# A change to a kernel

A Trainium2 kernel in Tile for eight cores. Each change is traced through the code before it is run; then its result is given, and at the end why.

## The inputs

From the reference program:

~~~python
kernel_name = 'mk_adaln_d1_jaxref_r8_f9248b'
_drawn_inputs = setup_float32
def setup_float32(seed: int=0):
    np.random.seed(seed)
    _w = jnp.asarray
    def _L0_attn_setup():
        import jax, jax.numpy as jnp
        import numpy as np
        D_MODEL, D_QKV, N_HEADS = (128, 64, 16)
        key = jax.random.key(0)
        k_x, k_qkv, k_out = jax.random.split(key, 3)
        X = jax.random.normal(k_x, (2, 256, D_MODEL), dtype=jnp.float32)
        W_qkv = jax.random.normal(k_qkv, (D_MODEL, 3 * D_QKV * N_HEADS), dtype=jnp.float32) * D_MODEL ** (-0.5)
        W_out = jax.random.normal(k_out, (D_QKV * N_HEADS, D_MODEL), dtype=jnp.float32) * (D_QKV * N_HEADS) ** (-0.5)
        return {'X': X, 'W_qkv': W_qkv, 'W_out': W_out}
    _L0_attn_in = _L0_attn_setup()
    def _L0_ffn_setup():
        import jax, jax.numpy as jnp
        import numpy as np
        E = 8
        TOP_K = 2
        DIM = 128
        HID = 256
        key = jax.random.key(0)
        k1, k2, k3, k4, k5 = jax.random.split(key, 5)
        s = 0.02
        x = jax.random.normal(k1, (2, 256, DIM), dtype=jnp.float32)
        Wg = jax.random.normal(k2, (DIM, E), dtype=jnp.float32) * s
        W1 = jax.random.normal(k3, (E, DIM, HID), dtype=jnp.float32) * s
        W2 = jax.random.normal(k4, (E, DIM, HID), dtype=jnp.float32) * s
        W3 = jax.random.normal(k5, (E, HID, DIM), dtype=jnp.float32) * s
        return {'x': x, 'Wg': Wg, 'W1': W1, 'W2': W2, 'W3': W3}
    _L0_ffn_in = _L0_ffn_setup()
    _L0_c = _w((lambda *s: np.random.randn(*s).astype(np.float32) * 0.05)(1, 128))
    _L0_wmod = _w((lambda *s: np.random.randn(*s).astype(np.float32) * 0.05)(128, 6 * 128) * 128 ** (-0.5))
    _d = {'L0_attn_X': _L0_attn_in['X'], 'L0_attn_W_qkv': _L0_attn_in['W_qkv'], 'L0_attn_W_out': _L0_attn_in['W_out'], 'L0_ffn_Wg': _L0_ffn_in['Wg'], 'L0_ffn_W1': _L0_ffn_in['W1'], 'L0_ffn_W2': _L0_ffn_in['W2'], 'L0_ffn_W3': _L0_ffn_in['W3'], 'L0_c': _L0_c, 'L0_wmod': _L0_wmod}
    _x0 = _d['L0_attn_X']
    _d['L0_attn_X'] = jax.random.normal(jax.random.fold_in(jax.random.key(0), 1), (1, 2048, 128), dtype=_x0.dtype)
    del _x0
    return _d
def setup_float32(seed=0):
    import zlib
    import numpy as np
    out = dict(_drawn_inputs(seed))
    spreads = {}
    factors = {'L0_ffn_Wg': 8.0, 'L0_ffn_W1': 8.0, 'L0_ffn_W2': 8.0, 'L0_ffn_W3': 8.0}
    for name, (base, spread) in spreads.items():
        noise = np.random.default_rng([zlib.crc32(name.encode()), seed]).standard_normal(out[name].shape)
        drawn = base * np.exp(spread * noise) if base else spread * noise
        out[name] = jnp.asarray(drawn.astype(out[name].dtype))
    for name, factor in factors.items():
        out[name] = (out[name] * factor).astype(out[name].dtype)
    return out
def setup_inputs():
    return {k: jnp.asarray(v).astype(jnp.bfloat16) for k, v in setup_float32(0).items()}
~~~

## The kernel

This version passes the check below.

~~~python
from concourse import mybir, bass
from concourse.kernels.custom_comms.mesh import tile_mesh_allgather_device, tile_mesh_alltoall_device
F32 = mybir.dt.float32
BF16 = mybir.dt.bfloat16
U32 = mybir.dt.uint32
AF = mybir.ActivationFunctionType
ALU = mybir.AluOpType
ET = mybir.EngineType
GROUPS = [list(range(8))]
NB = 4
T = 64
def input_shard_spec():
    return {"L0_attn_W_qkv": (None, ("core_a", "core_b", "hbm"))}
def kernel(tc, ins, outs):
    nc = tc.nc
    x, wqkv, wout = ins["L0_attn_X"], ins["L0_attn_W_qkv"], ins["L0_attn_W_out"]
    wg, w1, w2, w3 = ins["L0_ffn_Wg"], ins["L0_ffn_W1"], ins["L0_ffn_W2"], ins["L0_ffn_W3"]
    c, wmod = ins["L0_c"], ins["L0_wmod"]
    out = outs[0]
    pid = nc.sync.partition_id()
    xv = x[:].rearrange("b (p t) d -> p (b t) d", t=16)
    xh = x[:].rearrange("b (h p t) d -> (b h) p t d", h=2, t=16)
    outv = out[:].rearrange("b (p t) d -> p (b t) d", t=16)
    with tc.sbuf_pool(name="cst", bufs=1) as cst, \
         tc.sbuf_pool(name="wrk", bufs=2) as wrk, \
         tc.sbuf_pool(name="pp", bufs=4) as pp, \
         tc.psum_pool(name="pss", bufs=2) as pss, \
         tc.psum_pool(name="pso", bufs=1) as pso, \
         tc.psum_pool(name="psm", bufs=2) as psm, \
         tc.manual_schedule(engines={ET.PE, ET.Activation, ET.DVE, ET.SP}):
        x_sb = cst.tile([128, 16, 128], BF16, name="x_sb")
        w_sb = cst.tile([128, 384], BF16, name="w_sb")
        c_col = cst.tile([128, 1], BF16, name="c_col")
        wm_sb = cst.tile([128, 768], BF16, name="wm_sb")
        wo_sb = cst.tile([128, 8, 128], BF16, name="wo_sb")
        wg_sb = cst.tile([128, 8], BF16, name="wg_sb")
        w1_sb = cst.tile([128, 8, 256], BF16, name="w1_sb")
        w2_sb = cst.tile([128, 8, 256], BF16, name="w2_sb")
        w3_sb = cst.tile([128, 16, 128], BF16, name="w3_sb")
        xo_sb = cst.tile([T, NB, 128], BF16, name="xo_sb")
        nc.scalar.dma_start(out=c_col[:], in_=c[:].rearrange("a p -> p a"))
        nc.sync.dma_start(out=x_sb[:, 0:4, :], in_=xv[:, 0:4, :])
        nc.scalar.dma_start(out=wm_sb[:], in_=wmod[:, :])
        nc.sync.dma_start(out=x_sb[:, 4:8, :], in_=xv[:, 4:8, :])
        nc.scalar.dma_start(out=w_sb[:], in_=wqkv[:, :])
        nc.sync.dma_start(out=x_sb[:, 8:12, :], in_=xv[:, 8:12, :])
        nc.sync.dma_start(out=x_sb[:, 12:16, :], in_=xv[:, 12:16, :])
        nc.sync.dma_start(out=wo_sb[:], in_=wout[:, :].rearrange("(r p) d -> p r d", p=128))
        nc.sync.dma_start(out=w3_sb[:], in_=w3[:].rearrange("e (b p) d -> p (e b) d", p=128))
        nc.sync.dma_start(out=wg_sb[:], in_=wg[:, :])
        nc.sync.dma_start(out=w1_sb[:], in_=w1[:].rearrange("e d h -> d e h"))
        nc.sync.dma_start(out=w2_sb[:], in_=w2[:].rearrange("e d h -> d e h"))
        half, ti = pid // 4, pid % 4
        for b in range(NB):
            nc.sync.dma_start(out=xo_sb[:, b:b + 1, :],
                              in_=xh[bass.ds(half, 1), :, bass.ds(ti + 4 * b, 1), :].rearrange("h p t d -> (h p) t d"))
        ident_f = cst.tile([128, 128], F32, name="ident_f")
        ident = cst.tile([128, 128], BF16, name="ident")
        epsc = cst.tile([128, 1], F32, name="epsc")
        mhalf = cst.tile([128, 4], F32, name="mhalf")
        iota8 = cst.tile([128, 8], F32, name="iota8")
        v_aug = cst.tile([128, 16, 2, 65], BF16, name="v_aug")
        nc.gpsimd.memset(epsc[:], 1e-5)
        nc.gpsimd.memset(ident_f[:], 0.0)
        nc.gpsimd.affine_select(out=ident_f[:], in_=ident_f[:], compare_op=ALU.not_equal, fill=1.0,
                                base=0, pattern=[[-1, 128]], channel_multiplier=1)
        nc.gpsimd.tensor_copy(out=ident[:], in_=ident_f[:])
        nc.gpsimd.memset(mhalf[:], -0.5)
        nc.gpsimd.memset(v_aug[:, :, :, 64:65], 1.0)
        for e in range(8):
            nc.gpsimd.memset(iota8[:, e:e + 1], float(e))
        qT = cst.tile([128, 2048], BF16, name="qT")
        kT = cst.tile([128, 2048], BF16, name="kT")
        hT = cst.tile([128, 2048], BF16, name="hT")
        hn = cst.tile([128, 16, 128], BF16, name="hn")
        st = cst.tile([128, 16, 6], F32, name="st")
        mv = cst.tile([128, 16, 2], F32, name="mv")
        rs = cst.tile([128, 16], F32, name="rs")
        ve = cst.tile([128, 16], F32, name="ve")
        ec = cst.tile([128, 1], F32, name="ec")
        sc = cst.tile([128, 1], BF16, name="sc")
        modc = cst.tile([128, 6], F32, name="modc")
        opc = cst.tile([128, 6], F32, name="opc")
        sac = cst.tile([128, 1], BF16, name="sac")
        wq = cst.tile([128, 3, 128], BF16, name="wq")
        bqkv = cst.tile([128, 3], F32, name="bqkv")
        wraw = w_sb[:].rearrange("p (m t) -> p t m", t=3)
        def stats(t):
            nc.vector.bn_stats(out=st[:, t, :], in_=x_sb[:, t, :])
        def aggr(t):
            nc.vector.bn_aggr(out=mv[:, t, :], in_=st[:, t, :])
        def normalize(t, eng):
            eng.tensor_scalar(out=hn[:, t, :], in0=x_sb[:, t, :], scalar1=mv[:, t, 0:1], scalar2=rs[:, t:t + 1],
                              op0=ALU.subtract, op1=ALU.mult)
        def transposes(g):
            ps_t = psm.tile([128, 512], BF16, name="ps_t", tag="m")
            for i in range(4):
                nc.tensor.transpose(out=ps_t[:, i * 128:(i + 1) * 128], in_=hn[:, 4 * g + i, :], identity=ident[:])
            nc.vector.tensor_copy(out=hT[:, 512 * g:512 * g + 512], in_=ps_t[:])
        def proj(dst, t, g, pool=None, tag="m"):
            ps = psm.tile([128, 512], F32, name="ps_p", tag="m")
            nc.tensor.matmul(out=ps[:], lhsT=wq[:, t, :], rhs=hT[:, 512 * g:512 * g + 512], start=True, stop=True)
            return ps
        def proj_v(g):
            ps_v = psm.tile([128, 4, 128], F32, name="ps_v", tag="m")
            for i in range(4):
                nc.tensor.matmul(out=ps_v[:, i, :], lhsT=hT[:, (4 * g + i) * 128:(4 * g + i + 1) * 128], rhs=wq[:, 2, :], start=True, stop=True)
            nc.vector.tensor_copy(out=v_aug[:, 4 * g:4 * g + 4, :, 0:64], in_=ps_v[:].rearrange("p i (h d) -> p i h d", h=2))
        nc.scalar.preload_act_table_set("natural_log_exp_and_others")
        nc.scalar.activation(out=ec[:], in_=c_col[:], func=AF.Exp, scale=-1.0)
        for t in range(4):
            stats(t)
            if t:
                aggr(t - 1)
        nc.vector.tensor_scalar(out=ec[:], in0=ec[:], scalar1=1.0, scalar2=None, op0=ALU.add)
        aggr(3)
        nc.vector.reciprocal(out=ec[:], in_=ec[:])
        nc.scalar.activation(out=rs[:, 0:4], in_=mv[:, 0:4, 1], func=AF.Ln, bias=epsc[:])
        nc.scalar.activation(out=rs[:, 0:4], in_=rs[:, 0:4], func=AF.Exp, scale=-0.5)
        nc.scalar.preload_act_table_set("exp_and_others")
        nc.vector.tensor_tensor(out=sc[:], in0=ec[:], in1=c_col[:], op=ALU.mult)
        ps_mod = psm.tile([128, 512], F32, name="ps_mod", tag="m")
        for j in (1, 0, 2, 3, 4, 5):
            nc.tensor.matmul(out=ps_mod[:, j:j + 1], lhsT=wm_sb[:, j * 128:(j + 1) * 128], rhs=sc[:], start=True, stop=True)
        for t in range(4, 8):
            stats(t)
        nc.vector.tensor_copy(out=modc[:], in_=ps_mod[:, 0:6])
        nc.vector.tensor_scalar(out=opc[:], in0=ps_mod[:, 0:6], scalar1=1.0, scalar2=None, op0=ALU.add)
        nc.vector.tensor_copy(out=sac[:], in_=modc[:, 0:1])
        for t in range(4):
            normalize(t, nc.vector)
        nc.scalar.activation(out=wq[:], in_=wraw, func=AF.Copy, scale=opc[:, 1:2])
        transposes(0)
        ps_b = psm.tile([128, 512], F32, name="ps_b", tag="m")
        for t in range(3):
            nc.tensor.matmul(out=ps_b[:, t:t + 1], lhsT=wraw[:, t, :], rhs=sac[:], start=True, stop=True)
        nc.vector.tensor_copy(out=bqkv[:], in_=ps_b[:, 0:3])
        def k_evac(ps, g, parts=1):
            n = 512 // parts
            for j in range(parts):
                nc.vector.tensor_scalar(out=kT[:, 512 * g + j * n:512 * g + (j + 1) * n], in0=ps[:, j * n:(j + 1) * n],
                                        scalar1=bqkv[:, 1:2], scalar2=None, op0=ALU.add)
        ps_k = proj(kT, 1, 0)
        ps_q = proj(qT, 0, 0)
        k_evac(ps_k, 0, 2)
        nc.scalar.activation(out=qT[:, 0:512], in_=ps_q[:], func=AF.Identity, bias=bqkv[:, 0:1])
        def rstd_pool(g):
            ts = slice(4 * g, 4 * g + 4)
            nc.vector.tensor_scalar(out=ve[:, ts], in0=mv[:, ts, 1], scalar1=1e-5, scalar2=None, op0=ALU.add)
            nc.gpsimd.tensor_tensor(out=rs[:, ts], in0=ve[:, ts], in1=mhalf[:], op=ALU.pow)
        po = {}
        s_t = {}
        p_t = {}
        def emit_s(u):
            qb, kt = divmod(u, 16)
            s = pss.tile([128, 2, 512], F32, name="s", tag="s")
            s_t[u] = s
            for h in range(2):
                nc.tensor.matmul(out=s[:, h, :], lhsT=kT[64 * h:64 * h + 64, kt * 128:(kt + 1) * 128],
                                 rhs=qT[64 * h:64 * h + 64, qb * 512:qb * 512 + 512], start=True, stop=True)
        def emit_exp(u):
            p = pp.tile([128, 2, 512], BF16, name="p", tag="p")
            p_t[u] = p
            nc.scalar.activation(out=p[:], in_=s_t.pop(u)[:], func=AF.Exp, scale=0.125)
        def emit_pv(u):
            qb, kt = divmod(u, 16)
            if kt == 0:
                po[qb] = [pso.tile([128, 4, 65], F32, name=f"po{h}", tag=f"o{h}") for h in range(2)]
            p = p_t.pop(u)
            for h in range(2):
                for i in range(4):
                    nc.tensor.matmul(out=po[qb][h][:, i, :], lhsT=p[:, h, i * 128:(i + 1) * 128], rhs=v_aug[:, kt, h, :],
                                     start=(kt == 0 and i == 0), stop=(kt == 15), skip_group_check=True)
        rd = cst.tile([128, NB, 2, 4], F32, name="rd")
        def norm_block(qb):
            att = wrk.tile([128, 4, 2, 64], BF16, name="att", tag="att")
            for h in range(2):
                nc.vector.reciprocal(out=rd[:, qb, h, :], in_=po[qb][h][:, :, 64])
            for h in range(2):
                nc.vector.tensor_tensor(out=att[:, :, h, :], in0=po[qb][h][:, :, 0:64],
                                        in1=rd[:, qb, h, :].unsqueeze(2).to_broadcast([128, 4, 64]), op=ALU.mult)
            return att
        recvs, fins = {}, {}
        def send_block(qb, att):
            ps_t = psm.tile([128, 512], BF16, name="ps_at", tag="m")
            for i in range(4):
                nc.tensor.transpose(out=ps_t[:, i * 128:(i + 1) * 128], in_=att[:, i, :, :].rearrange("p h d -> p (h d)"), identity=ident[:])
            attT = cst.tile([128, 8, T], BF16, name=f"attT{qb}")
            nc.vector.tensor_scalar(out=attT[:].rearrange("p (h i) t -> p i h t", h=2), in0=ps_t[:].rearrange("p (i h t) -> p i h t", i=4, h=2),
                                    scalar1=bqkv[:, 2:3], scalar2=None, op0=ALU.add)
            recvs[qb] = cst.tile([128, 8, T], BF16, name=f"recv{qb}")
            tile_mesh_alltoall_device(tc, recvs[qb][:], attT[:], replica_groups=GROUPS)
        def post(qb, tail):
            recv = recvs[qb]
            ps_o = psm.tile([128, 512], F32, name="ps_wo", tag="m")
            for r in range(8):
                nc.tensor.matmul(out=ps_o[0:T, 0:128], lhsT=recv[:, r, :], rhs=wo[:, r, :], start=(r == 0), stop=(r == 7))
            x2 = wrk.tile([T, 128], F32, name="x2", tag="x2")
            nc.vector.tensor_tensor(out=x2[:], in0=ps_o[0:T, 0:128], in1=xo_sb[:, qb, :], op=ALU.add)
            st2 = wrk.tile([T, 6], F32, name="st2", tag="st2")
            mv2 = wrk.tile([T, 2], F32, name="mv2", tag="mv2")
            rs2 = wrk.tile([T, 2], F32, name="rs2", tag="rs2")
            nc.vector.bn_stats(out=st2[:], in_=x2[:])
            nc.vector.bn_aggr(out=mv2[:], in_=st2[:])
            nc.vector.tensor_scalar(out=rs2[:, 0:1], in0=mv2[:, 1:2], scalar1=1e-5, scalar2=None, op0=ALU.add)
            nc.gpsimd.tensor_tensor(out=rs2[:, 1:2], in0=rs2[:, 0:1], in1=mhalf[0:T, 0:1], op=ALU.pow)
            h2 = wrk.tile([T, 128], F32, name="h2", tag="h2")
            nc.vector.tensor_scalar(out=h2[:], in0=x2[:], scalar1=mv2[:, 0:1], scalar2=rs2[:, 1:2], op0=ALU.subtract, op1=ALU.mult)
            yield
            ps_h = psm.tile([128, 512], F32, name="ps_h", tag="m")
            nc.tensor.transpose(out=ps_h[:, 0:T], in_=h2[:], identity=ident_f[0:T, 0:T])
            h2f = wrk.tile([128, T], F32, name="h2f", tag="h2f")
            h2b = wrk.tile([128, T], BF16, name="h2b", tag="h2b")
            if tail:
                nc.scalar.activation(out=h2b[:], in_=ps_h[:, 0:T], func=AF.Identity, scale=opc[:, 4:5], bias=modc[:, 3:4])
            nc.vector.tensor_scalar(out=h2f[:], in0=ps_h[:, 0:T], scalar1=opc[:, 4:5], scalar2=modc[:, 3:4], op0=ALU.mult, op1=ALU.add)
            if not tail:
                nc.vector.tensor_copy(out=h2b[:], in_=h2f[:])
            yield
            def ffn_mm(ps, w, q):
                for e in range(4):
                    for j in range(2):
                        nc.tensor.matmul(out=ps[:, e, j, :], lhsT=w[:, 4 * q + e, j * 128:(j + 1) * 128], rhs=h2b[:], start=True, stop=True)
            def bank(name):
                return psm.tile([128, 4, 2, T], F32, name=name, tag="m")
            acts = wrk.tile([128, 8, 2, T], BF16, name="acts", tag="acts")
            if tail:
                s_h = pss.tile([128, 2, 512], F32, name="s_h", tag="s")
                s_g = pss.tile([128, 2, 512], F32, name="s_g", tag="s")
                hv = [s_h[:, q, :].rearrange("p (e j t) -> p e j t", e=4, j=2) for q in range(2)]
                gv = [s_g[:, q, :].rearrange("p (e j t) -> p e j t", e=4, j=2) for q in range(2)]
                ffn_mm(hv[0], w1_sb, 0)
            ps_l = psm.tile([128, 512], F32, name="ps_l", tag="m")
            nc.tensor.matmul(out=ps_l[0:T, 0:8], lhsT=h2f[:], rhs=wgf[:], start=True, stop=True)
            mx = wrk.tile([T, 8], F32, name="mx", tag="mx")
            ix = wrk.tile([T, 8], U32, name="ix", tag="ix")
            dd = wrk.tile([T, 2], F32, name="dd", tag="dd")
            oh = wrk.tile([T, 2, 8], F32, name="oh", tag="oh")
            wt = wrk.tile([T, 2], F32, name="wt", tag="wt")
            cw = wrk.tile([T, 8], F32, name="cw", tag="cw")
            lg = wrk.tile([T, 8], F32, name="lg", tag="lg")
            sc_w = 0.5 if tail else 0.25
            nc.vector.tensor_copy(out=lg[:], in_=ps_l[0:T, 0:8])
            nc.vector.max(out=mx[:], in_=lg[:])
            nc.vector.tensor_tensor(out=dd[:, 0:1], in0=mx[:, 0:1], in1=mx[:, 1:2], op=ALU.subtract)
            nc.vector.max_index(out=ix[:], in_max=mx[:], in_values=lg[:])
            if tail:
                hh = wrk.tile([128, 8, 2, T], BF16, name="hh", tag="hh")
                nc.scalar.activation(out=hh[:, 0:4], in_=hv[0], func=AF.Silu)
                ffn_mm(gv[0], w2_sb, 0)
                ffn_mm(hv[1], w1_sb, 1)
            nc.scalar.activation(out=dd[:, 1:2], in_=dd[:, 0:1], func=AF.Tanh, scale=0.5)
            for j in range(2):
                nc.vector.tensor_scalar(out=oh[:, j, :], in0=iota8[0:T, :], scalar1=ix[:, j:j + 1], scalar2=None, op0=ALU.is_equal)
            def weights():
                nc.vector.tensor_scalar(out=wt[:, 0:1], in0=dd[:, 1:2], scalar1=sc_w, scalar2=sc_w, op0=ALU.mult, op1=ALU.add)
                nc.vector.tensor_scalar(out=wt[:, 1:2], in0=dd[:, 1:2], scalar1=-sc_w, scalar2=sc_w, op0=ALU.mult, op1=ALU.add)
                nc.vector.tensor_scalar(out=cw[:], in0=oh[:, 0, :], scalar1=wt[:, 0:1], scalar2=None, op0=ALU.mult)
                nc.vector.scalar_tensor_tensor(out=cw[:], in0=oh[:, 1, :], scalar=wt[:, 1:2], in1=cw[:], op0=ALU.mult, op1=ALU.add)
            if tail:
                nc.scalar.activation(out=hh[:, 4:8], in_=hv[1], func=AF.Silu)
                nc.vector.tensor_tensor(out=acts[:, 0:4], in0=gv[0], in1=hh[:, 0:4], op=ALU.mult)
                ffn_mm(gv[1], w2_sb, 1)
                weights()
                nc.vector.tensor_tensor(out=acts[:, 4:8], in0=gv[1], in1=hh[:, 4:8], op=ALU.mult)
            else:
                weights()
                yield
                for q in range(2):
                    ph = bank("ps_hh")
                    ffn_mm(ph, w1_sb, q)
                    yield
                    th = wrk.tile([128, 4, 2, T], BF16, name="th", tag="th")
                    nc.scalar.activation(out=th[:], in_=ph[:], func=AF.Tanh, scale=0.5)
                    hm = wrk.tile([128, 4, 2, T], BF16, name="hm", tag="hm")
                    nc.vector.scalar_tensor_tensor(out=hm[:], in0=th[:], scalar=1.0, in1=ph[:], op0=ALU.add, op1=ALU.mult)
                    pg = bank("ps_gg")
                    ffn_mm(pg, w2_sb, q)
                    nc.vector.tensor_tensor(out=acts[:, 4 * q:4 * q + 4], in0=pg[:], in1=hm[:], op=ALU.mult)
                    yield
            acc = x2
            res = wrk.tile([T, 128], BF16, name="res", tag="res")
            for q in range(2):
                ps_y = psm.tile([128, 4, 128], F32, name="ps_y", tag="m")
                for e in range(4):
                    for j in range(2):
                        nc.tensor.matmul(out=ps_y[0:T, e, :], lhsT=acts[:, 4 * q + e, j, :], rhs=w3g[:, 2 * (4 * q + e) + j, :], start=(j == 0), stop=(j == 1))
                for e in range(4):
                    last = q == 1 and e == 3
                    nxt = res if last else wrk.tile([T, 128], F32, name="acc", tag="acc")
                    nc.vector.scalar_tensor_tensor(out=nxt[:], in0=ps_y[0:T, e, :], scalar=cw[:, 4 * q + e:4 * q + e + 1], in1=acc[:], op0=ALU.mult, op1=ALU.add)
                    acc = nxt
                if q == 0 and not tail:
                    yield
            fin = cst.tile([T, 8, 128], BF16, name=f"fin{qb}")
            tile_mesh_allgather_device(tc, fin[:], res[:], "R p f -> S p R f", replica_groups=GROUPS)
            fins[qb] = fin
        def store(qb):
            for hf in range(2):
                nc.sync.dma_start(out=outv[64 * hf:64 * hf + 64, 4 * qb:4 * qb + 4, :], in_=fins[qb][:, 4 * hf:4 * hf + 4, :])
        emit_s(0)
        emit_s(1)
        proj_v(0)
        def group(g):
            if g == 1:
                for t in range(4, 8):
                    aggr(t)
            else:
                for t in range(4 * g, 4 * g + 4):
                    stats(t)
                for t in range(4 * g, 4 * g + 4):
                    aggr(t)
            rstd_pool(g)
            yield
            for t in range(4 * g, 4 * g + 4):
                normalize(t, nc.vector)
            transposes(g)
            yield
            k_evac(proj(kT, 1, g), g)
            yield
            proj_v(g)
            yield
        gab = cst.tile([128, 2, 128], F32, name="gab")
        wo = cst.tile([128, 8, 128], BF16, name="wo")
        w3g = cst.tile([128, 16, 128], BF16, name="w3g")
        wgf = cst.tile([128, 8], F32, name="wgf")
        def q_rest(g):
            ps = proj(qT, 0, g)
            nc.vector.tensor_scalar(out=qT[:, 512 * g:512 * g + 512], in0=ps[:], scalar1=bqkv[:, 0:1], scalar2=None, op0=ALU.add)
        def gates():
            scb = cst.tile([128, 128], BF16, name="scb")
            gsg = cst.tile([128, 2, 128], F32, name="gsg")
            glo = cst.tile([128, 2, 128], F32, name="glo")
            nc.vector.tensor_copy(out=scb[:], in_=sc[:].to_broadcast([128, 128]))
            ps_g = psm.tile([128, 2, 128], F32, name="ps_g", tag="m")
            nc.tensor.matmul(out=ps_g[:, 0, :], lhsT=scb[:], rhs=wm_sb[:, 256:384], start=True, stop=True)
            nc.tensor.matmul(out=ps_g[:, 1, :], lhsT=scb[:], rhs=wm_sb[:, 640:768], start=True, stop=True)
            nc.vector.tensor_copy(out=gsg[:], in_=ps_g[:])
            nc.vector.tensor_scalar(out=gab[:], in0=gsg[:], scalar1=0.25, scalar2=None, op0=ALU.max)
            nc.vector.scalar_tensor_tensor(out=gab[:], in0=gsg[:], scalar=0.0, in1=gab[:], op0=ALU.is_ge, op1=ALU.mult)
            nc.vector.tensor_scalar(out=glo[:], in0=gsg[:], scalar1=-0.25, scalar2=None, op0=ALU.min)
            nc.vector.scalar_tensor_tensor(out=glo[:], in0=gsg[:], scalar=0.0, in1=glo[:], op0=ALU.is_lt, op1=ALU.mult)
            nc.vector.tensor_tensor(out=gab[:], in0=gab[:], in1=glo[:], op=ALU.add)
            nc.gpsimd.tensor_tensor(out=wo[:], in0=wo_sb[:], in1=gab[:, 0:1, :].to_broadcast([128, 8, 128]), op=ALU.mult)
            nc.gpsimd.tensor_tensor(out=w3g[:], in0=w3_sb[:], in1=gab[:, 1:2, :].to_broadcast([128, 16, 128]), op=ALU.mult)
            nc.vector.tensor_copy(out=wgf[:], in_=wg_sb[:])
        g1 = group(1)
        next(g1)
        next(g1)
        next(g1)
        next(g1)
        from collections import defaultdict
        todo = defaultdict(list)
        g2, g3 = group(2), group(3)
        for i in range(4):
            todo[i].append(lambda: next(g2))
            todo[4 + i].append(lambda: next(g3))
        todo[9].append(lambda: q_rest(1))
        todo[10].append(gates)
        todo[12].append(lambda: q_rest(2))
        todo[20].append(lambda: q_rest(3))
        N = 16 * NB
        atts = {}
        posts = {}
        def step(b):
            next(posts[b], None)
        for b in range(NB - 1):
            base = 16 * (b + 1)
            todo[base + 1].insert(0, lambda b=b: send_block(b, atts[b]))
            for off in (6, 9, 10, 11, 12, 12, 13, 13, 14, 14):
                todo[base + off].append(lambda b=b: step(b))
            if b:
                todo[base + 2].append(lambda b=b: store(b - 1))
        for u in range(N):
            emit_exp(u)
            if u + 2 < N:
                emit_s(u + 2)
            emit_pv(u)
            if u % 16 == 15:
                atts[u // 16] = norm_block(u // 16)
                b = u // 16
            if u % 16 == 5 and u > 16:
                posts[u // 16 - 1] = post(u // 16 - 1, False)
            for f in todo[u]:
                f()
        store(NB - 2)
        nc.scalar.preload_act_table_set("silu_and_others")
        send_block(NB - 1, atts[NB - 1])
        for _ in post(NB - 1, True):
            pass
        store(NB - 1)
~~~

## The check

Each version is built for the chip and then run in the instruction-level simulator with its race detector on. The run must end, and the outputs must be finite and agree with the reference within bounds. A version can fail by a data race, a semaphore race, a deadlock, NaN or inf, wrong values, a read of memory that it has not written, or a refusal by the build. The simulator fills memory that was never written with NaN and refuses most reads of bytes that still belong to an earlier tile. Tile gives a tile its slot at its first write; tiles of one tag take their slots in the order in which the code first writes them, while other ready work may be reordered; a deadlock over slots is found when the kernel is built.

## Change 1, to the kernel above

~~~diff
--- before.py
+++ after.py
@@ -9,6 +9,7 @@
 GROUPS = [list(range(8))]
 NB = 4
 T = 64
+TAIL_WARM = (20, 20)
 def input_shard_spec():
     return {"L0_attn_W_qkv": (None, ("core_a", "core_b", "hbm"))}
 def kernel(tc, ins, outs):
@@ -41,10 +42,9 @@
         nc.scalar.dma_start(out=c_col[:], in_=c[:].rearrange("a p -> p a"))
         nc.sync.dma_start(out=x_sb[:, 0:4, :], in_=xv[:, 0:4, :])
         nc.scalar.dma_start(out=wm_sb[:], in_=wmod[:, :])
-        nc.sync.dma_start(out=x_sb[:, 4:8, :], in_=xv[:, 4:8, :])
-        nc.scalar.dma_start(out=w_sb[:], in_=wqkv[:, :])
-        nc.sync.dma_start(out=x_sb[:, 8:12, :], in_=xv[:, 8:12, :])
-        nc.sync.dma_start(out=x_sb[:, 12:16, :], in_=xv[:, 12:16, :])
+        nc.sync.dma_start(out=w_sb[:], in_=wqkv[:, :])
+        for g in range(1, 4):
+            nc.sync.dma_start(out=x_sb[:, 4 * g:4 * g + 4, :], in_=xv[:, 4 * g:4 * g + 4, :])
         nc.sync.dma_start(out=wo_sb[:], in_=wout[:, :].rearrange("(r p) d -> p r d", p=128))
         nc.sync.dma_start(out=w3_sb[:], in_=w3[:].rearrange("e (b p) d -> p (e b) d", p=128))
         nc.sync.dma_start(out=wg_sb[:], in_=wg[:, :])
@@ -69,6 +69,16 @@
         nc.gpsimd.memset(v_aug[:, :, :, 64:65], 1.0)
         for e in range(8):
             nc.gpsimd.memset(iota8[:, e:e + 1], float(e))
+        sg = cst.tile([T, 2, 2], F32, name="sg")
+        hf = cst.tile([T, 2, 2], F32, name="hf")
+        for j, s in ((0, 0.25), (1, 0.5)):
+            nc.gpsimd.memset(sg[:, j, 0:1], s)
+            nc.gpsimd.memset(sg[:, j, 1:2], -s)
+            nc.gpsimd.memset(hf[:, j, :], s)
+        ones = cst.tile([T, 128], BF16, name="ones")
+        nc.gpsimd.memset(ones[:], 1.0)
+        warm = cst.tile([128, 128], BF16, name="warm")
+        nc.vector.memset(warm[:], 0.0)
         qT = cst.tile([128, 2048], BF16, name="qT")
         kT = cst.tile([128, 2048], BF16, name="kT")
         hT = cst.tile([128, 2048], BF16, name="hT")
@@ -106,48 +116,58 @@
             for i in range(4):
                 nc.tensor.matmul(out=ps_v[:, i, :], lhsT=hT[:, (4 * g + i) * 128:(4 * g + i + 1) * 128], rhs=wq[:, 2, :], start=True, stop=True)
             nc.vector.tensor_copy(out=v_aug[:, 4 * g:4 * g + 4, :, 0:64], in_=ps_v[:].rearrange("p i (h d) -> p i h d", h=2))
-        nc.scalar.preload_act_table_set("natural_log_exp_and_others")
-        nc.scalar.activation(out=ec[:], in_=c_col[:], func=AF.Exp, scale=-1.0)
-        for t in range(4):
-            stats(t)
-            if t:
-                aggr(t - 1)
-        nc.vector.tensor_scalar(out=ec[:], in0=ec[:], scalar1=1.0, scalar2=None, op0=ALU.add)
-        aggr(3)
-        nc.vector.reciprocal(out=ec[:], in_=ec[:])
-        nc.scalar.activation(out=rs[:, 0:4], in_=mv[:, 0:4, 1], func=AF.Ln, bias=epsc[:])
-        nc.scalar.activation(out=rs[:, 0:4], in_=rs[:, 0:4], func=AF.Exp, scale=-0.5)
-        nc.scalar.preload_act_table_set("exp_and_others")
-        nc.vector.tensor_tensor(out=sc[:], in0=ec[:], in1=c_col[:], op=ALU.mult)
-        ps_mod = psm.tile([128, 512], F32, name="ps_mod", tag="m")
-        for j in (1, 0, 2, 3, 4, 5):
-            nc.tensor.matmul(out=ps_mod[:, j:j + 1], lhsT=wm_sb[:, j * 128:(j + 1) * 128], rhs=sc[:], start=True, stop=True)
-        for t in range(4, 8):
-            stats(t)
-        nc.vector.tensor_copy(out=modc[:], in_=ps_mod[:, 0:6])
-        nc.vector.tensor_scalar(out=opc[:], in0=ps_mod[:, 0:6], scalar1=1.0, scalar2=None, op0=ALU.add)
-        nc.vector.tensor_copy(out=sac[:], in_=modc[:, 0:1])
-        for t in range(4):
-            normalize(t, nc.vector)
-        nc.scalar.activation(out=wq[:], in_=wraw, func=AF.Copy, scale=opc[:, 1:2])
-        transposes(0)
-        ps_b = psm.tile([128, 512], F32, name="ps_b", tag="m")
-        for t in range(3):
-            nc.tensor.matmul(out=ps_b[:, t:t + 1], lhsT=wraw[:, t, :], rhs=sac[:], start=True, stop=True)
-        nc.vector.tensor_copy(out=bqkv[:], in_=ps_b[:, 0:3])
-        def k_evac(ps, g, parts=1):
-            n = 512 // parts
-            for j in range(parts):
-                nc.vector.tensor_scalar(out=kT[:, 512 * g + j * n:512 * g + (j + 1) * n], in0=ps[:, j * n:(j + 1) * n],
+        ps_w = pss.tile([128, 2, 512], F32, name="ps_w", tag="s")
+        def keep_warm(n):
+            for _ in range(n):
+                nc.tensor.matmul(out=ps_w[:, 0, 0:128], lhsT=warm[:], rhs=warm[:], start=True, stop=True)
+        def k_evac(ps, g, cuts=(0, 512)):
+            for lo, hi in zip(cuts, cuts[1:]):
+                nc.vector.tensor_scalar(out=kT[:, 512 * g + lo:512 * g + hi], in0=ps[:, lo:hi],
                                         scalar1=bqkv[:, 1:2], scalar2=None, op0=ALU.add)
-        ps_k = proj(kT, 1, 0)
-        ps_q = proj(qT, 0, 0)
-        k_evac(ps_k, 0, 2)
-        nc.scalar.activation(out=qT[:, 0:512], in_=ps_q[:], func=AF.Identity, bias=bqkv[:, 0:1])
         def rstd_pool(g):
             ts = slice(4 * g, 4 * g + 4)
             nc.vector.tensor_scalar(out=ve[:, ts], in0=mv[:, ts, 1], scalar1=1e-5, scalar2=None, op0=ALU.add)
             nc.gpsimd.tensor_tensor(out=rs[:, ts], in0=ve[:, ts], in1=mhalf[:], op=ALU.pow)
+            for t in range(4 * g, 4 * g + 4):
+                normalize(t, nc.gpsimd)
+        def group_stats(g):
+            for t in range(4 * g, 4 * g + 4):
+                stats(t)
+                if t > 4 * g:
+                    aggr(t - 1)
+            aggr(4 * g + 3)
+        nc.scalar.preload_act_table_set("natural_log_exp_and_others")
+        nc.scalar.activation(out=ec[:], in_=c_col[:], func=AF.Exp, scale=-1.0)
+        keep_warm(22)
+        group_stats(0)
+        nc.vector.tensor_scalar(out=ec[:], in0=ec[:], scalar1=1.0, scalar2=None, op0=ALU.add)
+        nc.vector.tensor_tensor(out=sc[:], in0=c_col[:], in1=ec[:], op=ALU.divide)
+        nc.scalar.activation(out=rs[:, 0:4], in_=mv[:, 0:4, 1], func=AF.Ln, bias=epsc[:])
+        nc.scalar.activation(out=rs[:, 0:4], in_=rs[:, 0:4], func=AF.Exp, scale=-0.5)
+        nc.scalar.preload_act_table_set("exp_and_others")
+        ps_mod = psm.tile([128, 512], F32, name="ps_mod", tag="m")
+        for j in (1, 0, 2, 3, 4, 5):
+            nc.tensor.matmul(out=ps_mod[:, j:j + 1], lhsT=wm_sb[:, j * 128:(j + 1) * 128], rhs=sc[:], start=True, stop=True)
+        nc.vector.tensor_scalar(out=opc[:], in0=ps_mod[:, 0:6], scalar1=1.0, scalar2=None, op0=ALU.add)
+        nc.vector.tensor_copy(out=sac[:], in_=ps_mod[:, 0:1])
+        nc.gpsimd.tensor_scalar(out=wq[:, 0:2, :], in0=wraw[:, 0:2, :], scalar1=opc[:, 1:2], scalar2=None, op0=ALU.mult)
+        for t in range(4):
+            normalize(t, nc.vector)
+        nc.vector.tensor_copy(out=modc[:], in_=ps_mod[:, 0:6])
+        keep_warm(4)
+        ps_b = psm.tile([128, 512], F32, name="ps_b", tag="m")
+        for t in range(3):
+            nc.tensor.matmul(out=ps_b[:, t:t + 1], lhsT=wraw[:, t, :], rhs=sac[:], start=True, stop=True)
+        nc.gpsimd.tensor_scalar(out=wq[:, 2, :], in0=wraw[:, 2, :], scalar1=opc[:, 1:2], scalar2=None, op0=ALU.mult)
+        transposes(0)
+        nc.vector.tensor_copy(out=bqkv[:], in_=ps_b[:, 0:3])
+        keep_warm(6)
+        group_stats(1)
+        rstd_pool(1)
+        ps_q = proj(qT, 0, 0)
+        ps_k = proj(kT, 1, 0)
+        nc.scalar.activation(out=qT[:, 0:512], in_=ps_q[:], func=AF.Identity, bias=bqkv[:, 0:1])
+        k_evac(ps_k, 0, (0, 128, 512))
         po = {}
         s_t = {}
         p_t = {}
@@ -190,7 +210,7 @@
                                     scalar1=bqkv[:, 2:3], scalar2=None, op0=ALU.add)
             recvs[qb] = cst.tile([128, 8, T], BF16, name=f"recv{qb}")
             tile_mesh_alltoall_device(tc, recvs[qb][:], attT[:], replica_groups=GROUPS)
-        def post(qb, tail):
+        def ln2(qb):
             recv = recvs[qb]
             ps_o = psm.tile([128, 512], F32, name="ps_wo", tag="m")
             for r in range(8):
@@ -206,124 +226,128 @@
             nc.gpsimd.tensor_tensor(out=rs2[:, 1:2], in0=rs2[:, 0:1], in1=mhalf[0:T, 0:1], op=ALU.pow)
             h2 = wrk.tile([T, 128], F32, name="h2", tag="h2")
             nc.vector.tensor_scalar(out=h2[:], in0=x2[:], scalar1=mv2[:, 0:1], scalar2=rs2[:, 1:2], op0=ALU.subtract, op1=ALU.mult)
-            yield
-            ps_h = psm.tile([128, 512], F32, name="ps_h", tag="m")
-            nc.tensor.transpose(out=ps_h[:, 0:T], in_=h2[:], identity=ident_f[0:T, 0:T])
-            h2f = wrk.tile([128, T], F32, name="h2f", tag="h2f")
-            h2b = wrk.tile([128, T], BF16, name="h2b", tag="h2b")
-            if tail:
-                nc.scalar.activation(out=h2b[:], in_=ps_h[:, 0:T], func=AF.Identity, scale=opc[:, 4:5], bias=modc[:, 3:4])
-            nc.vector.tensor_scalar(out=h2f[:], in0=ps_h[:, 0:T], scalar1=opc[:, 4:5], scalar2=modc[:, 3:4], op0=ALU.mult, op1=ALU.add)
-            if not tail:
-                nc.vector.tensor_copy(out=h2b[:], in_=h2f[:])
-            yield
-            def ffn_mm(ps, w, q):
-                for e in range(4):
-                    for j in range(2):
-                        nc.tensor.matmul(out=ps[:, e, j, :], lhsT=w[:, 4 * q + e, j * 128:(j + 1) * 128], rhs=h2b[:], start=True, stop=True)
-            def bank(name):
-                return psm.tile([128, 4, 2, T], F32, name=name, tag="m")
-            acts = wrk.tile([128, 8, 2, T], BF16, name="acts", tag="acts")
-            if tail:
-                s_h = pss.tile([128, 2, 512], F32, name="s_h", tag="s")
-                s_g = pss.tile([128, 2, 512], F32, name="s_g", tag="s")
-                hv = [s_h[:, q, :].rearrange("p (e j t) -> p e j t", e=4, j=2) for q in range(2)]
-                gv = [s_g[:, q, :].rearrange("p (e j t) -> p e j t", e=4, j=2) for q in range(2)]
-                ffn_mm(hv[0], w1_sb, 0)
+            return x2, h2
+        def ffn_mm(ps, w, q, h2b):
+            for e in range(4):
+                for j in range(2):
+                    nc.tensor.matmul(out=ps[:, e, j, :], lhsT=w[:, 4 * q + e, j * 128:(j + 1) * 128], rhs=h2b[:], start=True, stop=True)
+        def top2(h2f):
             ps_l = psm.tile([128, 512], F32, name="ps_l", tag="m")
             nc.tensor.matmul(out=ps_l[0:T, 0:8], lhsT=h2f[:], rhs=wgf[:], start=True, stop=True)
+            lg = wrk.tile([T, 8], F32, name="lg", tag="lg")
             mx = wrk.tile([T, 8], F32, name="mx", tag="mx")
             ix = wrk.tile([T, 8], U32, name="ix", tag="ix")
             dd = wrk.tile([T, 2], F32, name="dd", tag="dd")
-            oh = wrk.tile([T, 2, 8], F32, name="oh", tag="oh")
-            wt = wrk.tile([T, 2], F32, name="wt", tag="wt")
-            cw = wrk.tile([T, 8], F32, name="cw", tag="cw")
-            lg = wrk.tile([T, 8], F32, name="lg", tag="lg")
-            sc_w = 0.5 if tail else 0.25
             nc.vector.tensor_copy(out=lg[:], in_=ps_l[0:T, 0:8])
             nc.vector.max(out=mx[:], in_=lg[:])
             nc.vector.tensor_tensor(out=dd[:, 0:1], in0=mx[:, 0:1], in1=mx[:, 1:2], op=ALU.subtract)
             nc.vector.max_index(out=ix[:], in_max=mx[:], in_values=lg[:])
-            if tail:
-                hh = wrk.tile([128, 8, 2, T], BF16, name="hh", tag="hh")
-                nc.scalar.activation(out=hh[:, 0:4], in_=hv[0], func=AF.Silu)
-                ffn_mm(gv[0], w2_sb, 0)
-                ffn_mm(hv[1], w1_sb, 1)
+            return ix, dd
+        def combine(ix, dd, kind):
+            wt = wrk.tile([T, 2], F32, name="wt", tag="wt")
+            c0 = wrk.tile([T, 2, 8], F32, name="c0", tag="c0")
+            cw = wrk.tile([T, 8], BF16, name="cw", tag="cw")
+            dg = wrk.tile([T, T, 8], BF16, name="dg", tag="dg")
+            nc.vector.scalar_tensor_tensor(out=wt[:], in0=sg[:, kind, :], scalar=dd[:, 1:2], in1=hf[:, kind, :], op0=ALU.mult, op1=ALU.add)
+            for j in range(2):
+                nc.vector.tensor_scalar(out=c0[:, j, :], in0=iota8[0:T, :], scalar1=ix[:, j:j + 1], scalar2=wt[:, j:j + 1], op0=ALU.is_equal, op1=ALU.mult)
+            nc.vector.tensor_tensor(out=cw[:], in0=c0[:, 0, :], in1=c0[:, 1, :], op=ALU.add)
+            nc.vector.tensor_tensor(out=dg[:], in0=id8[:], in1=cw[:].unsqueeze(1).to_broadcast([T, T, 8]), op=ALU.mult)
+            return dg
+        def spread(dg):
+            ps_c = psm.tile([128, T, 8], F32, name="ps_c", tag="m")
+            nc.tensor.matmul(out=ps_c[:].rearrange("p t e -> p (t e)"), lhsT=ones[:], rhs=dg[:].rearrange("p t e -> p (t e)"), start=True, stop=True)
+            return ps_c
+        def weigh(acts, ps_c, q):
+            nc.vector.tensor_tensor(out=acts[:, 4 * q:4 * q + 4], in0=acts[:, 4 * q:4 * q + 4],
+                                    in1=ps_c[:, :, 4 * q:4 * q + 4].rearrange("p t e -> p e t").unsqueeze(2).to_broadcast([128, 4, 2, T]), op=ALU.mult)
+        def finish(qb, x2, acts):
+            ps_y = psm.tile([128, 512], F32, name="ps_y", tag="m")
+            for k in range(16):
+                nc.tensor.matmul(out=ps_y[0:T, 0:128], lhsT=acts[:, k // 2, k % 2, :], rhs=w3g[:, k, :], start=(k == 0), stop=(k == 15))
+            res = wrk.tile([T, 128], BF16, name="res", tag="res")
+            nc.vector.tensor_tensor(out=res[:], in0=ps_y[0:T, 0:128], in1=x2[:], op=ALU.add)
+            fins[qb] = cst.tile([T, 8, 128], BF16, name=f"fin{qb}")
+            tile_mesh_allgather_device(tc, fins[qb][:], res[:], "R p f -> S p R f", replica_groups=GROUPS)
+        def h2_tiles():
+            return (wrk.tile([128, T], F32, name="h2f", tag="h2f"), wrk.tile([128, T], BF16, name="h2b", tag="h2b"),
+                    wrk.tile([128, 8, 2, T], BF16, name="acts", tag="acts"))
+        def post(qb):
+            x2, h2 = ln2(qb)
+            yield
+            h2f, h2b, acts = h2_tiles()
+            ps_h = psm.tile([128, 512], F32, name="ps_h", tag="m")
+            nc.tensor.transpose(out=ps_h[:, 0:T], in_=h2[:], identity=ident_f[0:T, 0:T])
+            nc.vector.tensor_scalar(out=h2f[:], in0=ps_h[:, 0:T], scalar1=opc[:, 4:5], scalar2=modc[:, 3:4], op0=ALU.mult, op1=ALU.add)
+            nc.vector.tensor_copy(out=h2b[:], in_=h2f[:])
+            yield
+            ix, dd = top2(h2f)
+            for q in range(2):
+                ph = psm.tile([128, 4, 2, T], F32, name="ps_hh", tag="m")
+                ffn_mm(ph, w1_sb, q, h2b)
+                yield
+                th = wrk.tile([128, 4, 2, T], BF16, name="th", tag="th")
+                hm = wrk.tile([128, 4, 2, T], BF16, name="hm", tag="hm")
+                nc.scalar.activation(out=th[:], in_=ph[:], func=AF.Tanh, scale=0.5)
+                if q == 0:
+                    nc.scalar.activation(out=dd[:, 1:2], in_=dd[:, 0:1], func=AF.Tanh, scale=0.5)
+                nc.vector.scalar_tensor_tensor(out=hm[:], in0=th[:], scalar=1.0, in1=ph[:], op0=ALU.add, op1=ALU.mult)
+                pg = psm.tile([128, 4, 2, T], F32, name="ps_gg", tag="m")
+                ffn_mm(pg, w2_sb, q, h2b)
+                nc.vector.tensor_tensor(out=acts[:, 4 * q:4 * q + 4], in0=pg[:], in1=hm[:], op=ALU.mult)
+                if q == 0:
+                    dg = combine(ix, dd, 0)
+                yield
+            ps_c = spread(dg)
+            for q in range(2):
+                weigh(acts, ps_c, q)
+            yield
+            finish(qb, x2, acts)
+        def post_tail(qb):
+            keep_warm(TAIL_WARM[0])
+            x2, h2 = ln2(qb)
+            keep_warm(TAIL_WARM[1])
+            h2f, h2b, acts = h2_tiles()
+            ps_h = psm.tile([128, 512], F32, name="ps_h", tag="m")
+            nc.tensor.transpose(out=ps_h[:, 0:T], in_=h2[:], identity=ident_f[0:T, 0:T])
+            ps_h2 = psm.tile([128, 512], F32, name="ps_h2", tag="m")
+            nc.tensor.transpose(out=ps_h2[:, 0:T], in_=h2[:], identity=ident_f[0:T, 0:T])
+            nc.vector.tensor_scalar(out=h2f[:], in0=ps_h[:, 0:T], scalar1=opc[:, 4:5], scalar2=modc[:, 3:4], op0=ALU.mult, op1=ALU.add)
+            nc.scalar.activation(out=h2b[:], in_=ps_h2[:, 0:T], func=AF.Identity, scale=opc[:, 4:5], bias=modc[:, 3:4])
+            s_h = pss.tile([128, 2, 512], F32, name="s_h", tag="s")
+            s_g = pss.tile([128, 2, 512], F32, name="s_g", tag="s")
+            hv = [s_h[:, q, :].rearrange("p (e j t) -> p e j t", e=4, j=2) for q in range(2)]
+            gv = [s_g[:, q, :].rearrange("p (e j t) -> p e j t", e=4, j=2) for q in range(2)]
+            ix, dd = top2(h2f)
+            ffn_mm(hv[0], w1_sb, 0, h2b)
+            ffn_mm(gv[0], w2_sb, 0, h2b)
+            ffn_mm(hv[1], w1_sb, 1, h2b)
+            ffn_mm(gv[1], w2_sb, 1, h2b)
+            hh = wrk.tile([128, 8, 2, T], BF16, name="hh", tag="hh")
+            nc.scalar.activation(out=hh[:, 0:4], in_=hv[0], func=AF.Silu)
             nc.scalar.activation(out=dd[:, 1:2], in_=dd[:, 0:1], func=AF.Tanh, scale=0.5)
-            for j in range(2):
-                nc.vector.tensor_scalar(out=oh[:, j, :], in0=iota8[0:T, :], scalar1=ix[:, j:j + 1], scalar2=None, op0=ALU.is_equal)
-            def weights():
-                nc.vector.tensor_scalar(out=wt[:, 0:1], in0=dd[:, 1:2], scalar1=sc_w, scalar2=sc_w, op0=ALU.mult, op1=ALU.add)
-                nc.vector.tensor_scalar(out=wt[:, 1:2], in0=dd[:, 1:2], scalar1=-sc_w, scalar2=sc_w, op0=ALU.mult, op1=ALU.add)
-                nc.vector.tensor_scalar(out=cw[:], in0=oh[:, 0, :], scalar1=wt[:, 0:1], scalar2=None, op0=ALU.mult)
-                nc.vector.scalar_tensor_tensor(out=cw[:], in0=oh[:, 1, :], scalar=wt[:, 1:2], in1=cw[:], op0=ALU.mult, op1=ALU.add)
-            if tail:
-                nc.scalar.activation(out=hh[:, 4:8], in_=hv[1], func=AF.Silu)
-                nc.vector.tensor_tensor(out=acts[:, 0:4], in0=gv[0], in1=hh[:, 0:4], op=ALU.mult)
-                ffn_mm(gv[1], w2_sb, 1)
-                weights()
-                nc.vector.tensor_tensor(out=acts[:, 4:8], in0=gv[1], in1=hh[:, 4:8], op=ALU.mult)
-            else:
-                weights()
-                yield
-                for q in range(2):
-                    ph = bank("ps_hh")
-                    ffn_mm(ph, w1_sb, q)
-                    yield
-                    th = wrk.tile([128, 4, 2, T], BF16, name="th", tag="th")
-                    nc.scalar.activation(out=th[:], in_=ph[:], func=AF.Tanh, scale=0.5)
-                    hm = wrk.tile([128, 4, 2, T], BF16, name="hm", tag="hm")
-                    nc.vector.scalar_tensor_tensor(out=hm[:], in0=th[:], scalar=1.0, in1=ph[:], op0=ALU.add, op1=ALU.mult)
-                    pg = bank("ps_gg")
-                    ffn_mm(pg, w2_sb, q)
-                    nc.vector.tensor_tensor(out=acts[:, 4 * q:4 * q + 4], in0=pg[:], in1=hm[:], op=ALU.mult)
-                    yield
-            acc = x2
-            res = wrk.tile([T, 128], BF16, name="res", tag="res")
+            nc.scalar.activation(out=hh[:, 4:8], in_=hv[1], func=AF.Silu)
+            dg = combine(ix, dd, 1)
+            ps_c = spread(dg)
             for q in range(2):
-                ps_y = psm.tile([128, 4, 128], F32, name="ps_y", tag="m")
-                for e in range(4):
-                    for j in range(2):
-                        nc.tensor.matmul(out=ps_y[0:T, e, :], lhsT=acts[:, 4 * q + e, j, :], rhs=w3g[:, 2 * (4 * q + e) + j, :], start=(j == 0), stop=(j == 1))
-                for e in range(4):
-                    last = q == 1 and e == 3
-                    nxt = res if last else wrk.tile([T, 128], F32, name="acc", tag="acc")
-                    nc.vector.scalar_tensor_tensor(out=nxt[:], in0=ps_y[0:T, e, :], scalar=cw[:, 4 * q + e:4 * q + e + 1], in1=acc[:], op0=ALU.mult, op1=ALU.add)
-                    acc = nxt
-                if q == 0 and not tail:
-                    yield
-            fin = cst.tile([T, 8, 128], BF16, name=f"fin{qb}")
-            tile_mesh_allgather_device(tc, fin[:], res[:], "R p f -> S p R f", replica_groups=GROUPS)
-            fins[qb] = fin
+                nc.vector.tensor_tensor(out=acts[:, 4 * q:4 * q + 4], in0=gv[q], in1=hh[:, 4 * q:4 * q + 4], op=ALU.mult)
+            for q in range(2):
+                weigh(acts, ps_c, q)
+            finish(qb, x2, acts)
         def store(qb):
-            for hf in range(2):
-                nc.sync.dma_start(out=outv[64 * hf:64 * hf + 64, 4 * qb:4 * qb + 4, :], in_=fins[qb][:, 4 * hf:4 * hf + 4, :])
+            nc.sync.dma_start(out=outv[:, 4 * qb:4 * qb + 4, :].rearrange("(h p) t d -> p h (t d)", h=2),
+                              in_=fins[qb][:].rearrange("p (h t) d -> p h (t d)", h=2))
         emit_s(0)
         emit_s(1)
         proj_v(0)
-        def group(g):
-            if g == 1:
-                for t in range(4, 8):
-                    aggr(t)
-            else:
-                for t in range(4 * g, 4 * g + 4):
-                    stats(t)
-                for t in range(4 * g, 4 * g + 4):
-                    aggr(t)
-            rstd_pool(g)
-            yield
-            for t in range(4 * g, 4 * g + 4):
-                normalize(t, nc.vector)
-            transposes(g)
-            yield
-            k_evac(proj(kT, 1, g), g)
-            yield
-            proj_v(g)
-            yield
+        group_stats(2)
+        rstd_pool(2)
+        transposes(1)
         gab = cst.tile([128, 2, 128], F32, name="gab")
         wo = cst.tile([128, 8, 128], BF16, name="wo")
         w3g = cst.tile([128, 16, 128], BF16, name="w3g")
         wgf = cst.tile([128, 8], F32, name="wgf")
+        id8 = cst.tile([T, T, 8], BF16, name="id8")
         def q_rest(g):
             ps = proj(qT, 0, g)
             nc.vector.tensor_scalar(out=qT[:, 512 * g:512 * g + 512], in0=ps[:], scalar1=bqkv[:, 0:1], scalar2=None, op0=ALU.add)
@@ -343,34 +367,42 @@
             nc.vector.tensor_tensor(out=gab[:], in0=gab[:], in1=glo[:], op=ALU.add)
             nc.gpsimd.tensor_tensor(out=wo[:], in0=wo_sb[:], in1=gab[:, 0:1, :].to_broadcast([128, 8, 128]), op=ALU.mult)
             nc.gpsimd.tensor_tensor(out=w3g[:], in0=w3_sb[:], in1=gab[:, 1:2, :].to_broadcast([128, 16, 128]), op=ALU.mult)
+            nc.gpsimd.tensor_copy(out=id8[:], in_=ident[0:T, 0:T].unsqueeze(2).to_broadcast([T, T, 8]))
             nc.vector.tensor_copy(out=wgf[:], in_=wg_sb[:])
-        g1 = group(1)
-        next(g1)
-        next(g1)
-        next(g1)
-        next(g1)
+        def stats_step(g):
+            group_stats(g)
+            rstd_pool(g)
+        def project(g):
+            k_evac(proj(kT, 1, g), g)
         from collections import defaultdict
         todo = defaultdict(list)
-        g2, g3 = group(2), group(3)
-        for i in range(4):
-            todo[i].append(lambda: next(g2))
-            todo[4 + i].append(lambda: next(g3))
-        todo[9].append(lambda: q_rest(1))
-        todo[10].append(gates)
-        todo[12].append(lambda: q_rest(2))
+        todo[0].append(lambda: project(1))
+        todo[1].append(lambda: proj_v(1))
+        todo[2].append(lambda: stats_step(3))
+        todo[3].append(lambda: transposes(2))
+        todo[4].append(lambda: project(2))
+        todo[5].append(lambda: proj_v(2))
+        todo[7].append(lambda: transposes(3))
+        todo[8].append(lambda: project(3))
+        todo[9].append(lambda: proj_v(3))
+        todo[10].append(lambda: q_rest(1))
+        todo[11].append(gates)
+        todo[13].append(lambda: q_rest(2))
         todo[20].append(lambda: q_rest(3))
         N = 16 * NB
         atts = {}
         posts = {}
         def step(b):
+            if b not in posts:
+                posts[b] = post(b)
             next(posts[b], None)
         for b in range(NB - 1):
             base = 16 * (b + 1)
-            todo[base + 1].insert(0, lambda b=b: send_block(b, atts[b]))
-            for off in (6, 9, 10, 11, 12, 12, 13, 13, 14, 14):
+            todo[base].append(lambda b=b: send_block(b, atts[b]))
+            for off in (5, 8, 10, 11, 12, 13, 13, 14):
                 todo[base + off].append(lambda b=b: step(b))
             if b:
-                todo[base + 2].append(lambda b=b: store(b - 1))
+                todo[base + 6].append(lambda b=b: store(b - 1))
         for u in range(N):
             emit_exp(u)
             if u + 2 < N:
@@ -378,14 +410,11 @@
             emit_pv(u)
             if u % 16 == 15:
                 atts[u // 16] = norm_block(u // 16)
-                b = u // 16
-            if u % 16 == 5 and u > 16:
-                posts[u // 16 - 1] = post(u // 16 - 1, False)
             for f in todo[u]:
                 f()
-        store(NB - 2)
+        ps_w = pss.tile([128, 2, 512], F32, name="ps_w2", tag="s")
         nc.scalar.preload_act_table_set("silu_and_others")
         send_block(NB - 1, atts[NB - 1])
-        for _ in post(NB - 1, True):
-            pass
+        store(NB - 2)
+        post_tail(NB - 1)
         store(NB - 1)
~~~

### Trace

1. The diff in order.
 - `TAIL_WARM` constant; `w_sb` load moves from the scalar to the sync queue; the three later `x_sb` loads become a loop.
 - New `sg`, `hf` `[64,2,2]` F32, `ones`, `warm` BF16.
 - The prologue is rewritten: `ps_w` (tag `s`), `keep_warm`, `group_stats`, Pool `normalize`, `wq` on Pool, `divide`, `cuts` in `k_evac`.
 - `post` splits into `ln2`, `top2`, `combine`, `spread`, `weigh`, `finish`, `post`, `post_tail`; weights now scale `acts` before `w3g`.
 - `store` becomes one DMA; `group` goes; `id8` is added in `gates`.
 - The `todo` table is new; `ps_w2` (tag `s`) follows the loop.

2. Loads. The loop gives g=1: `4:8`, g=2: `8:12`, g=3: `12:16`, the removed slices. `w_sb` keeps one writer. All sixteen rows have a writer before `stats`.

3. Tag `s`: two slots of two banks. `ps_w` takes the first at the first of 22 warm matmuls; `s(0)` takes the second. Does `s(1)` wait for ever? `ps_w` has no reader, and its last writer is `keep_warm(6)`, earlier on PE, so its release comes. The closure's `ps_w` is rebound to `ps_w2` after the loop, so the tail's warm matmuls do not touch the old tile. In the tail `ps_w2` follows `s(62)`, freed by `emit_exp(62)`; `s_h` follows `s(63)`; `s_g` follows `ps_w2`, whose last writer is `keep_warm(TAIL_WARM[1])`, issued before `ffn_mm(gv[0], ...)`. No cycle. `warm` is zeroed by `nc.vector.memset` before use.

4. Tag `m`, prologue: `ps_mod`, `ps_b`, `ps_t`, `ps_q`, `ps_k`, then `ps_v`. `ps_t` needs `ps_mod`'s release, whose last reader is the `modc` copy, ahead of the `hT` copy on DVE. PE issues the `ps_b` matmuls before the transposes, so `bqkv` has its source. `ps_q` follows both evacuations. Two banks suffice.

5. Who writes `hn` and `wq` now? Group 0 of `hn` comes from DVE, groups 1 to 3 from Pool in `rstd_pool`, reading `mv` and `rs` in SBUF. `wq[:, 0:2, :]` and `wq[:, 2, :]` come from Pool, reading SBUF `wraw` and `opc`. No Pool operand is in PSUM. Pool's two pointer scalars `mv` and `rs` are both F32.

6. `todo` by hand. u=0: `project(1)`; u=1: `proj_v(1)`; `transposes(1)` ran before the loop. `emit_s(4)` is issued at u=2 and reads kT columns 512 on: written. `emit_pv(4)` at u=4: `v_aug` group 1 written. u=3: `transposes(2)`, u=4: `project(2)`, before `emit_s(8)` at u=6; `proj_v(2)` at 5 before `emit_pv(8)`. u=2: stats of group 3, u=7: transposes, u=8: `project(3)`, before `emit_s(12)` at u=10; `proj_v(3)` at 9. `q_rest(1)` at 10 precedes `emit_s(16)` at 14; `q_rest(2)` at 13 precedes `emit_s(32)` at 30; `q_rest(3)` at 20 precedes `emit_s(48)` at 46. `gates` at 11 precedes the first `ln2` at 21.

7. `post` resumes. Offsets 5, 8, 10, 11, 12, 13, 13, 14 are eight; `post` has seven yields and an end, so the eighth runs `finish`. For b=0 that is u=30; `store(0)` is at u=38. For b=2 `finish` is at u=62, before the trailing `store(2)`. Each `fins` entry exists when named.

8. `store`. Old: row 64·hf+p, slot t, from `fins[p, 4·hf+t]`. New: `(h p) t d -> p h (t d)` against `p (h t) d -> p h (t d)`. h=1, p=3, t=2 gives row 67 from `fins[3, 6]` both ways. The SBUF side takes partitions from dim 0 only.

9. Weighting. `dg[t', t, e]` is `id8 * cw`; `ones` sums over t', so `ps_c[p, t, e] = cw[t, e]`, 64·8 F32 = 2048 bytes, one bank. `weigh` has one PSUM input, so VectorE's limit of one PSUM tensor holds. `kind` 0 gives ±0.25·tanh + 0.25 against `hm` = 2·silu; `kind` 1 gives 0.5 with Silu. `finish` accumulates 16 matmuls with `start` only at k=0. The arithmetic agrees with the old `cw` chain, apart from BF16 rounding. `id8` has its Pool writer in `gates`.

10. `combine`, operand by operand. `wt` uses one pointer scalar, `dd[:, 1:2]`, F32. Next:
`nc.vector.tensor_scalar(out=c0[:, j, :], in0=iota8[0:T, :], scalar1=ix[:, j:j + 1], scalar2=wt[:, j:j + 1], op0=ALU.is_equal, op1=ALU.mult)`.
`ix` is declared `wrk.tile([T, 8], U32, ...)`, `wt` is `wrk.tile([T, 2], F32, ...)`. May the two pointers differ? The Trainium skill (DVE scalar operands) states that the engine keeps one dtype register for both pointer scalars, so two in one instruction must share a dtype. The removed code compared with `ix` under `scalar2=None` and multiplied by `wt` in a separate instruction, so it never mixed them. No line converts `ix` to F32. This instruction breaks the operand rule at every call, for j=0 and j=1, in `post` and `post_tail`.

11. Other PSUM sharing. In the tail ACT reads `ps_h2` and DVE reads `ps_h`, different banks. In `post`, ACT's Tanh and DVE's `hm` both read `ph`, but `hm` needs `th`, which orders them. `dd[:, 1:2]` is written by ACT before `combine` reads it. Tail tag `m` runs `ps_at`, `ps_wo`, `ps_h`, `ps_h2`, `ps_l`, `ps_c`, `ps_y`; each predecessor's readers depend only on earlier work.

12. `ALU.divide` takes SBUF `c_col` and `ec`, both starting at partition 0; its result c/(1+exp(-c)) is the old product. The Trainium skill names a DIVIDE ALU operation on VectorE.

13. Weighing. Slots, ordering, table and arithmetic close. What remains is the mixed U32/F32 pointer pair of step 10, present on every schedule. The printed lines do not show whether the builder tests it; if it does not, and each scalar is read at its own type, the values would be right. The operand rule is explicit, so a refusal at build is the likelier forecast, ahead of anything at run time.

Verdict before the run: the build refuses it (chance of passing: 37 in 100).

### Result

The version was refused by the build.

~~~text
AssertionError: Scalar1 (dt.uint32) and Scalar2 (dt.float32) are both pointer scalars; the engine reads both at one dtype (imm_dtype) — match their dtypes or pass one as a literal.
~~~

## Trying a fix

Step 10 found this fault. The message's Scalar1 (dt.uint32) is `ix[:, j:j + 1]` and its Scalar2 (dt.float32) is `wt[:, j:j + 1]`, both pointers of the `c0` instruction in `combine`. Converting `ix` once in `top2` supplies F32 indices to `post` and `post_tail` alike and keeps the fused instruction.

~~~diff
--- before.py
+++ after.py
@@ -243,5 +243,7 @@
             nc.vector.tensor_tensor(out=dd[:, 0:1], in0=mx[:, 0:1], in1=mx[:, 1:2], op=ALU.subtract)
             nc.vector.max_index(out=ix[:], in_max=mx[:], in_values=lg[:])
-            return ix, dd
+            ixf = wrk.tile([T, 8], F32, name="ixf", tag="ixf")
+            nc.vector.tensor_copy(out=ixf[:], in_=ix[:])
+            return ixf, dd
         def combine(ix, dd, kind):
             wt = wrk.tile([T, 2], F32, name="wt", tag="wt")
~~~

Both pointers are then F32, and indices 0 to 7 convert exactly, so `is_equal` against `iota8` still selects the same expert. The new tag costs two slots of 32 bytes per partition and adds one DVE copy whose source is already written. The other two-pointer instructions pair F32 with F32. The remaining risk is in code behind the refusal: the broadcast PSUM read in `weigh`, the unbuilt `post_tail`, and BF16 rounding of `cw`. Chance of passing: 82 in 100.

The patched version stopped with an error in the simulator.

~~~text
concourse.bass_interp.WorkerFailure: Worker process crashed during simulation: 1 (exit code 1), 2 (exit code 1), 3 (exit code 1), 4 (exit code 1), 5 (exit code 1), 6 (exit code 1), 7 (exit code 1), 8 (exit code 1)
Worker 1 raised NotImplementedError: DVE TensorTensor wait:S[DVE_88]>=10 out=[dt.bfloat16@sc_185_set:[[1, 128], [1, 1]]] in=[dt.bfloat16@c_col_118_set:[[1, 128], [1, 1]], dt.float32@ec_184_set:[[1, 128], [1, 1]]] op=AluOpType.divide  update:S[DVE_88]++1 layer=timed_kernel: divide has no VectorE implementation on trn2 (neuron-cc rejects it); use GpSimd
(The other workers' errors are in this exception's `raised`, and on stderr.)
~~~

### A second try, on top of the first

The run shows that the dtype refusal is gone: the build finished, and a second fault that it had hidden now stops the simulator. Worker 1's line names a DVE TensorTensor with BF16 `c_col`, F32 `ec`, BF16 `sc` and op divide, which has no VectorE implementation on trn2. The change set this off by replacing the reciprocal of `ec` and the product with `c_col` by `nc.vector.tensor_tensor(..., op=ALU.divide)`. It is the only printed divide, and it runs in the prologue on every core. The repair must supply c/(1+exp(-c)) through supported operations. The message offers GpSimd, but the removed pair already passed with these tiles and dtypes, stays on DVE and adds no engine crossing before the `ps_mod` matmuls. Only that line is undone.

~~~diff
--- before.py
+++ after.py
@@ -142,5 +142,6 @@
         group_stats(0)
         nc.vector.tensor_scalar(out=ec[:], in0=ec[:], scalar1=1.0, scalar2=None, op0=ALU.add)
-        nc.vector.tensor_tensor(out=sc[:], in0=c_col[:], in1=ec[:], op=ALU.divide)
+        nc.vector.reciprocal(out=ec[:], in_=ec[:])
+        nc.vector.tensor_tensor(out=sc[:], in0=ec[:], in1=c_col[:], op=ALU.mult)
         nc.scalar.activation(out=rs[:, 0:4], in_=mv[:, 0:4, 1], func=AF.Ln, bias=epsc[:])
         nc.scalar.activation(out=rs[:, 0:4], in_=rs[:, 0:4], func=AF.Exp, scale=-0.5)
~~~

Both lines ran in the passing kernel, on the same tiles, so the unsupported operation is gone and `sc` keeps its old value. `ec` has no other reader, and DVE order with Tile's waits covers the in-place step. Everything after the prologue is still unsimulated: the race detector on the Pool normalizes, the broadcast PSUM read in `weigh`, and the BF16 expert weights against the bounds. Those are the remaining risk. Chance of passing: 83 in 100.

The patched version passed the check.

The pass confirms that converted F32 indices and the reciprocal pair satisfy the check and its bounds; the patched version was not run on a chip. The patch cures both faults and adds no ordering beyond data flow. It gives up the one-instruction divide and adds a DVE copy per `top2`. "`ec` has no other reader" overlooks the earlier add of 1.0, which reads `ec` before the reciprocal. No other printed place needs mending.

## Why change 1 failed

The refusal's message gives the rule: the engine reads both pointer scalars of an instruction at one dtype. In the older kernel the index comparison had `scalar2=None` and `wt` entered in another instruction, so the two never met. By the printed order, `combine` is first called in the fourth `next` of `post(0)`, at u=27, with j=0 first.

The runs showed a second fault. An elementwise `tensor_tensor` with `ALU.divide` has no VectorE implementation on trn2; this rule comes from the simulator's message. The Trainium skill's VectorE page names a divide ALU operation as a stage of Reciprocal's program, which does not make it a legal op of `tensor_tensor`. The older kernel was protected by computing `nc.vector.reciprocal` of `ec` first and then multiplying by `c_col`. The build let the divide through, and it appeared only when the simulator reached it, so curing the dtype pair alone was not enough.

On a chip. The build refuses this version, so no program exists and nothing reaches a chip.

The trace in hindsight. Step 10 decided the first result: it quoted the instruction, set U32 beside F32 and applied the one-register rule. The refusal settles step 13's open doubt, since the builder does test the pair.

Step 12 was right about the value and wrong about the operation: it took the divide stage inside Reciprocal for support of `ALU.divide` in `tensor_tensor`, and the first try's run stopped there. The dtype refusal had hidden it. Step 13 was therefore false where it said that the pointer pair was what remained, and where it said that the values would be right if the builder let the pair through: the divide remained too, and the simulator would have stopped at it.

Recounts agree for step 7, where seven yields and eight offsets put `finish` for b=0 at u=30 and `store(0)` at u=38, for step 8, where h=1, p=3, t=2 gives row 67 from `fins[3, 6]` both ways, and for step 9, where 64·8 F32 values make 2048 bytes. The slots, order and arithmetic of steps 3 to 9 and 11 were not run for the refused version; the patched version leaves those lines in place, apart from its added copy in `top2`, and passes.

To carry over. Where a VectorE instruction takes two `[P, 1]` pointer operands, as after two instructions are fused into one, compare the declared dtypes of both tiles; a U32 index from `max_index` beside an F32 weight is refused. When reciprocal and multiply are fused into `ALU.divide`, check that the instruction itself supports that op on its engine: an ALU stage used inside another instruction is no proof.
